# A change to a kernel

A Trainium2 kernel in raw Bass. Each change is traced through the code before it is run; then its result is given, and at the end why.

## The inputs

The reference program's inputs, by name, type and shape:

~~~text
x: float32 [8, 256, 128]
ctx_1024: float32 [8, 256, 128]
g_xattn: float32 [4]
g_ffn: float32 [4]
L0_xattn_igate_kernel: float32 [384, 4]
L0_xattn_igate_bias: float32 [4]
L0_xattn_fgate_kernel: float32 [384, 4]
L0_xattn_fgate_bias: float32 [4]
L0_xattn_rms_scale: float32 [32]
L0_ffn_router_w: float32 [128, 8]
L0_ffn_w1: float32 [8, 128, 512]
L0_ffn_b1: float32 [8, 512]
L0_ffn_w2: float32 [8, 512, 128]
L0_ffn_b2: float32 [8, 128]
L0_ffn_gamma: float32 [8, 128]
L0_ffn_beta: float32 [8, 128]
L1_xattn_Wq: float32 [128, 128]
L1_xattn_Wk: float32 [128, 128]
L1_xattn_Wv: float32 [128, 128]
L1_ffn_router_w: float32 [32, 128]
L1_ffn_router_bias: float32 [32]
L1_ffn_gate_w: float32 [32, 128, 128]
L1_ffn_up_w: float32 [32, 128, 128]
L1_ffn_down_w: float32 [32, 128, 128]
L1_ffn_sgate_w: float32 [512, 128]
L1_ffn_sup_w: float32 [512, 128]
L1_ffn_sdown_w: float32 [128, 512]
L2_xattn_Wq: float32 [128, 128]
L2_xattn_Wkv: float32 [16, 128]
L2_xattn_Wc: float32 [128, 128]
L2_ffn_q_w: float32 [128, 128]
L2_ffn_q_b: float32 [128]
L2_ffn_k_w: float32 [128, 64]
L2_ffn_k_b: float32 [64]
L2_ffn_v_w: float32 [128, 64]
L2_ffn_v_b: float32 [64]
L2_ffn_o_w: float32 [128, 128]
L2_ffn_o_b: float32 [128]
L2_ffn_router_w: float32 [128, 8]
L2_ffn_router_b: float32 [8]
L2_ffn_w1: float32 [8, 128, 256]
L2_ffn_b1: float32 [8, 256]
L2_ffn_w2: float32 [8, 256, 128]
L2_ffn_b2: float32 [8, 128]
L3_xattn_Wq: float32 [128, 128]
L3_xattn_bq: float32 [128]
L3_xattn_Wk: float32 [128, 128]
L3_xattn_bk: float32 [128]
L3_xattn_Wv: float32 [128, 128]
L3_xattn_bv: float32 [128]
L3_ffn_gate_w: float32 [8, 128]
L3_ffn_lb_bias: float32 [8]
L3_ffn_w1: float32 [8, 128, 128]
L3_ffn_w2: float32 [8, 128, 128]
L3_ffn_cfc: float32 [128, 128]
L3_ffn_cproj: float32 [128, 128]
~~~

## The kernel

This version passes the check below. Parts that the changes do not touch are left out, as marked.

~~~python
from contextlib import ExitStack
import numpy as np
import concourse.bass as bass
from concourse import mybir
F32 = mybir.dt.float32
F16 = mybir.dt.float16
BF16 = mybir.dt.bfloat16
U32 = mybir.dt.uint32
ALU = mybir.AluOpType
ACT = mybir.ActivationFunctionType
X_AXIS = mybir.AxisListType.X
P = 128
B, S, D = 8, 256, 128
N = B * S
T = N // P
CH = 512
NC_ = N // CH
TC = CH // P
BLK = 32
HG = P // BLK
SHIFT = 1024.0
NEG = -1e30
LN_EPS = 1e-5
class Steps:
    def __init__(self, sem):
        self.sem, self.n = sem, 0
    def inc(self, ins):
        ins.then_inc(self.sem, 1)
        self.n = self.n + 1
    def link(self, eng, ins):
        self.inc(ins)
        eng.wait_ge(self.sem, self.n)
class Ctx:
    pass
def layer_norm(nc, k, final_pool=None):
    k.ln_calls += 1
    c0 = k.ln_calls - 1
    with nc.Block() as block:
        @block.vector
        def _(dve):
            st = k.dve_steps
            for t in range(T):
                st.inc(nc.vector.bn_stats(k.stats[:, t, :], k.x[:, t, :]))
            dve.wait_ge(st.sem, st.n)
            for t in range(T):
                st.inc(nc.vector.bn_aggr(k.mv[:, t, :], k.stats[:, t, :]))
            dve.wait_ge(st.sem, st.n)
            nc.vector.tensor_scalar(k.std[:, :], k.mv[:, :, 1], LN_EPS, None, ALU.add).then_inc(k.ln_var, 1)
            dve.wait_ge(k.ln_std, c0 + 1)
            st.link(dve, nc.vector.reciprocal(k.rstd[:, :], k.std[:, :]))
            for t in range(T):
                nc.vector.tensor_scalar(k.xn[:, t, :], k.x[:, t, :], k.mv[:, t, 0:1], k.rstd[:, t:t + 1],
                                        ALU.subtract, ALU.mult).then_inc(k.ln_xn, 1)
        @block.tensor
        def _(pe):
            for t in range(T):
                pe.wait_ge(k.ln_xn, c0 * T + t + 1)
                nc.tensor.transpose(k.ps[:, t // TC, (t % TC) * P:(t % TC + 1) * P], k.xn[:, t, :],
                                    k.ident[:, :]).then_inc(k.ln_tp, 1)
        @block.scalar
        def _(act):
            act.wait_ge(k.ln_var, c0 + 1)
            nc.scalar.activation(k.std[:, :], k.std[:, :], ACT.Sqrt).then_inc(k.ln_std, 1)
            for c in range(NC_):
                act.wait_ge(k.ln_tp, c0 * T + TC * (c + 1))
                nc.scalar.activation(k.xnT[:, c * CH:(c + 1) * CH], k.ps[:, c, :], ACT.Copy)
def setup(nc, k):
    loads = [(k.x[:, :, :], k.d["x"].rearrange("(t p) d -> p t d", p=P)),
# ... lines 69 to 82 stand in the diff
            for t in range(T):
                nc.tensor.transpose(k.ps[:, t // TC, (t % TC) * P:(t % TC + 1) * P], k.attn[:, t, :],
                                    k.ident[:, :]).then_inc(k.ctx_tp, 1)
        @block.scalar
        def _(act):
            act.wait_ge(k.setup_in, 16 * len(loads))
            nc.scalar.activation(k.tanh_g[:, :], k.gates_raw[:, :], ACT.Tanh)
            for c in range(NC_):
                act.wait_ge(k.ctx_tp, TC * (c + 1))
# ... lines 92 to 98 stand in the diff
            nc.vector.tensor_copy(k.cmask[:, :], k.misc[:, 0:S + P])
            nc.vector.tensor_copy(k.identb[:, :], k.ident[:, :])
def mlstm(nc, k):
    NH, HD = 4, 32
    R = B * NH
    W3 = S + P
    SC = float(1.0 / np.sqrt(HD))
    wide = k.P4
    g_ = [k.misc[0:R, i * S:(i + 1) * S] for i in range(8)]
    f_, nf, ex, cs, a_, M_, nM, em = g_
    aT, emT = k.small[:, 0:2 * R].rearrange("p (t r) -> p t r", t=2), k.small[:, 64:64 + 2 * R].rearrange("p (t r) -> p t r", t=2)
    ss = k.small[:, 128:128 + T * NH]
    Vm = k.V[:, 0:T * NH * (HD + 1)].rearrange("p (t h e) -> p t h e", t=T, h=NH)
    wg = k.w["l0_gate"][:, :].rearrange("p (c n) -> p c n", c=3)
    gb = k.w["l0_gbias"]
    dT = [wide[:, i * W3:(i + 1) * W3] for i in range(2)]
    cT = [wide[:, (2 + i) * W3:(3 + i) * W3] for i in range(2)]
    nrm = wide[:, 4 * W3:4 * W3 + 64]
    rms = wide[:, 4 * W3 + 64:4 * W3 + 192]
    sq = wide[:, 4 * W3 + 192:4 * W3 + 448]
# ... lines 119 to 125 stand in the diff
        dve.wait_ge(s_o, NH * (b + 1))
        st.link(dve, nc.vector.tensor_tensor(n, o[:, :, :, HD], emT[:, :, NH * b:NH * b + NH], ALU.max))
        st.link(dve, nc.vector.tensor_scalar(n, n, 1e-6, None, ALU.add))
        st.link(dve, nc.vector.reciprocal(n, n))
        at = k.attn[:, 2 * b:2 * b + 2, :].rearrange("p t (h e) -> p t h e", h=NH)
        ins = nc.vector.tensor_tensor(at, o[:, :, :, 0:HD], n.unsqueeze(3).to_broadcast([P, 2, NH, HD]), ALU.mult)
        ins.then_inc(s_nrm, 1)
        dve.wait_ge(s_nrm, b + 1)
        st.link(dve, nc.vector.tensor_tensor(sq.rearrange("p (t e) -> p t e", t=2), k.attn[:, 2 * b:2 * b + 2, :],
                                             k.attn[:, 2 * b:2 * b + 2, :], ALU.mult))
        st.link(dve, nc.vector.tensor_reduce(ss[:, 2 * NH * b:2 * NH * (b + 1)],
                                             sq.rearrange("p (g e) -> p g e", e=HD), X_AXIS, ALU.add))
    with nc.Block() as block:
        @block.sync
        def _(sp):
            for t in range(T):
                sp.dma_start(Vm[:, t, :, 0:HD], k.d["ctx"][t * P:(t + 1) * P, :].rearrange("p (h e) -> p h e", h=NH)
                             ).then_inc(s_v, 16)
        @block.gpsimd
        def _(pool):
            nc.gpsimd.memset(Vm[:, :, :, HD:HD + 1], 1.0).then_inc(s_v, 1)
        @block.tensor
        def _(pe):
            pe.wait_ge(s_w, 1)
            out = k.ps[0:2 * R, 6, 0:S]
            for b in range(B):
                w0 = NH * (B - 1 - b)
                for c, src in ((0, k.xnT), (1, k.ctxT)):
                    mm = nc.tensor.matmul(out, wg[:, c, w0:w0 + 2 * R], src[:, b * S:(b + 1) * S],
                                          start=(b == 0 and c == 0), stop=(b == B - 1 and c == 1))
            mm.then_inc(s_g, 1)
            pe.wait_ge(s_f, 2)
            for i, src in enumerate((a_, em)):
                for t in range(2):
                    mm = nc.tensor.transpose(k.ps[:, 7, 64 * i + 32 * t:64 * i + 32 * t + 32],
                                             src[:, t * P:(t + 1) * P], k.ident[0:R, 0:R])
# ... lines 162 to 180 stand in the diff
                pe.wait_ge(s_c, r + 1)
                if h == 0 and b >= 2:
                    pe.wait_ge(s_nrm, b - 1)
                o = k.ps[:, 4 + b % 2, 0:2 * NH * (HD + 1)].rearrange("p (t h e) -> p t h e", t=2, h=NH)
                c = cT[r % 2]
                nc.tensor.matmul(o[:, 0, h, :], c[:, 0:P], Vm[:, 2 * b, h, :], start=True, stop=True)
# ... lines 187 to 192 stand in the diff
                    scores(r)
                if r:
                    weigh(r - 1)
# ... lines 196 to 201 stand in the diff
            act.wait_ge(s_ps, 1)
            st.link(act, nc.scalar.activation(ex[:, :], nf[:, :], ACT.Exp, scale=-1.0))
            nc.scalar.activation(cs[:, :], ex[:, :], ACT.Ln, bias=1.0).then_inc(s_ps, 1)
            act.wait_ge(s_f, 1)
            nc.scalar.activation(em[:, :], M_[:, :], ACT.Exp, scale=-1.0).then_inc(s_f, 1)
            act.wait_ge(s_tt, 1)
            for r in range(R):
                act.wait_ge(s_L, r + 1)
                if r >= 2:
                    act.wait_ge(s_c, r - 1)
                lg = k.ps[:, 2 + r % 2, :]
                nc.scalar.activation(dT[r % 2][:, 0:S], lg[:, 0:S], ACT.Exp, bias=aT[:, 0, r:r + 1])
                nc.scalar.activation(dT[r % 2][:, S:W3], lg[:, S:W3], ACT.Exp, bias=aT[:, 1, r:r + 1]).then_inc(s_d, 1)
            act.wait_ge(s_var, 1)
            nc.scalar.activation(ss, ss, ACT.Sqrt).then_inc(s_std, 1)
        @block.vector
# ... lines 218 to 223 stand in the diff
            st.link(dve, nc.vector.tensor_tensor_scan(cs[:, :], ex[:, :], k.zeros[0:R, 0:S], 0.0, ALU.add, ALU.add))
            st.link(dve, nc.vector.scalar_tensor_tensor(a_[:, :], k.ps[0:R, 6, 0:S], gb[0:R, 0:1], cs[:, :], ALU.add, ALU.subtract))
            st.link(dve, nc.vector.tensor_tensor_scan(nf[:, :], a_[:, :], a_[:, :], -3e38, ALU.max, ALU.max))
            nc.vector.tensor_tensor(M_[:, :], cs[:, :], nf[:, :], ALU.add).then_inc(s_f, 1)
            dve.wait_ge(s_f, 2)
            nc.vector.tensor_scalar(nM[:, :], nf[:, :], -1.0, None, ALU.mult).then_inc(s_f, 1)
            dve.wait_ge(s_tp, 1)
            nc.vector.tensor_copy(k.small[:, 0:128], k.ps[:, 7, 0:128]).then_inc(s_tt, 1)
            for r in range(R):
                b, h = divmod(r, NH)
                dve.wait_ge(s_st, r + 1)
                dve.wait_ge(s_d, r + 1)
                if r >= 2:
                    dve.wait_ge(s_o, r - 1)
                nc.vector.scalar_tensor_tensor(cT[r % 2][:, :], k.ps[:, r % 2, 0:W3], SC, dT[r % 2][:, :],
                                               ALU.mult, ALU.mult).then_inc(s_c, 1)
                if h == 0 and b:
                    normalise(dve, st, b - 1)
            normalise(dve, st, B - 1)
            st.link(dve, nc.vector.tensor_scalar(ss, ss, 1.0 / HD, 1e-6, ALU.mult, ALU.add))
            nc.vector.tensor_scalar(rms, k.w["l0_rms"][:, :], 1.0, None, ALU.add).then_inc(s_var, 1)
            dve.wait_ge(s_std, 1)
            st.link(dve, nc.vector.reciprocal(ss, ss))
            at = k.attn[:, :, :].rearrange("p t (h e) -> p t h e", h=NH)
            st.link(dve, nc.vector.tensor_tensor(at, at, ss.rearrange("p (t h) -> p t h", h=NH).unsqueeze(3).to_broadcast([P, T, NH, HD]), ALU.mult))
            st.link(dve, nc.vector.tensor_tensor(k.attn[:, :, :], k.attn[:, :, :], rms.unsqueeze(1).to_broadcast([P, T, D]), ALU.mult))
            st.link(dve, nc.vector.scalar_tensor_tensor(k.x[:, :, :], k.attn[:, :, :], k.tanh_g[:, 0:1], k.x[:, :, :], ALU.mult, ALU.add))
def aux_views(k, spec):
    out, at = {}, 0
    for name, width in spec:
        out[name] = k.aux[:, at:at + width]
        at += width
    return out
class Weights:
    LIFT = 2048.0
    STAGE = 1024
    def __init__(self, k, cfg):
        self.k, self.cfg = k, cfg
        E, self.nub, nf = cfg["E"], cfg["nub"], cfg["nf"]
        self.dn = E * nf * P
        self.up = E * self.nub * P
        half = k.big[:, self.dn:self.dn + self.up].bitcast(F16)
        self.hi, self.lo = half[:, 0:self.up], half[:, self.up:2 * self.up]
        self.experts = cfg["piece"]
        self.cols = self.experts * self.nub * P
        self.pieces = E // self.experts
        end = 16 * N // 2
        self.ring = [k.big[:, end - (i + 1) * self.STAGE:end - (i + 1) * self.STAGE + self.cols] for i in range(2)]
        assert self.pieces * self.experts == E and self.cols <= self.STAGE and self.dn + self.up <= end - 2 * self.STAGE
        self.s_in = [k.sem(f"{cfg['tag']}_piece_in{i}") for i in range(2)]
        self.s_hi, self.s_rest, self.s_done = [k.sem(f"{cfg['tag']}_piece_{n}") for n in ("hi", "rest", "split")]
    def load(self, sp, p):
        if p >= 2:
            sp.wait_ge(self.s_done, p - 1)
        sp.dma_start(self.ring[p % 2], self.k.d[self.cfg["tag"] + "_up"][:, p * self.cols:(p + 1) * self.cols]
                     ).then_inc(self.s_in[p % 2], 16)
    def split(self, nc, pool, p):
        cols, w = slice(p * self.cols, (p + 1) * self.cols), self.ring[p % 2]
        pool.wait_ge(self.s_in[p % 2], 16 * (p // 2 + 1))
        nc.gpsimd.tensor_copy(self.hi[:, cols], w).then_inc(self.s_hi, 1)
        pool.wait_ge(self.s_hi, p + 1)
        nc.gpsimd.tensor_tensor(w, w, self.hi[:, cols], ALU.subtract).then_inc(self.s_rest, 1)
        pool.wait_ge(self.s_rest, p + 1)
        nc.gpsimd.tensor_scalar(self.lo[:, cols], w, self.LIFT, None, ALU.mult).then_inc(self.s_done, 1)
    def down(self, e, f):
        at = (e * self.cfg["nf"] + f) * P
        return self.k.big[:, at:at + P]
    def up_cols(self, e, f):
        at = (e * self.nub + f) * P
        return slice(at, at + P)
def load_layer(nc, k, cfg, sp):
    tag, E, per = cfg["tag"], cfg["E"], cfg["nf"] * P
    width = k.d[tag + "_aux"].shape[1]
    sp.dma_start(k.aux[:, 0:width], k.d[tag + "_aux"]).then_inc(k.aux_in, 16)
    k.aux_n += 1
    k.w_n += 1
    for p in range(2):
        cfg["weights"].load(sp, p)
    for q in range(4):
        a, b = E * q // 4 * per, E * (q + 1) // 4 * per
        sp.dma_start(k.big[:, a:b], k.d[tag + "_dn"][:, a:b]).then_inc(k.w_in[q], 16)
def route(nc, k, cfg):
    tag, E, K = cfg["tag"], cfg["route_E"], cfg["K"]
    kind = cfg["route"]
    src = cfg["src"](k)
    a = aux_views(k, cfg["aux"])
    L = k.misc[:, 0:T * E].rearrange("p (t e) -> p t e", e=E)
    Lb = k.misc[:, 512:512 + T * E].rearrange("p (t e) -> p t e", e=E)
    eq = k.misc[:, 1024:1024 + T * E].rearrange("p (t e) -> p t e", e=E)
    tmp = k.misc[:, 1536:1536 + T * E].rearrange("p (t e) -> p t e", e=E)
# ... lines 314 to 316 left out
    one = k.small[:, 24 * T:25 * T]
    idx_i = k.idx_i[:, :].rearrange("p (t j) -> p t j", j=8)
    G = k.G[:, :, 0:E]
    gT = k.V[0:E, 0:N]
    s_mm, s_arg, s_exp, s_g, s_tp, s_ev, s_b = [k.sem(f"{tag}_r_{n}") for n in
# ... lines 322 to 324 left out
    s_xh = k.sem(f"{tag}_x_hi")
    with nc.Block() as block:
        @block.gpsimd
        def _(pool):
            weights.split(nc, pool, 0)
            pool.wait_ge(s_xh, 1)
            nc.gpsimd.tensor_tensor(k.xl, src, k.xh, ALU.subtract)
            weights.split(nc, pool, 1)
        @block.sync
        def _(sp):
            load_layer(nc, k, cfg, sp)
        @block.tensor
        def _(pe):
            pe.wait_ge(k.aux_in, 16 * k.aux_n)
            for t in range(T):
                mm = nc.tensor.matmul(k.ps[:, 7, t * E:(t + 1) * E], src[:, t * P:(t + 1) * P], a["router"],
# ... lines 341 to 353 left out
        def _(act):
            nc.scalar.activation(k.xh, src, ACT.Copy).then_inc(s_xh, 1)
            act.wait_ge(s_xh, 1)
            nc.scalar.activation(k.xs, k.xh, ACT.Copy, scale=1.0 / Weights.LIFT)
# ... lines 358 to 361 left out
            if has_bias_rows:
                act.wait_ge(s_tp, 1)
                nc.scalar.activation(gT, k.ps[0:E, 0:4, :].rearrange("p a b -> p (a b)"), ACT.Copy).then_inc(s_ev, 1)
                act.wait_ge(s_b, 1)
                nc.scalar.activation(k.attn[:, :, :], k.ps[:, 0:4, :].rearrange("p a (t d) -> p (a t) d", d=D), ACT.Copy)
        @block.vector
        def _(dve):
# ... lines 369 to 383 left out
            dve.wait_ge(st.sem, st.n)
            for t in range(T):
                st.inc(nc.vector.max_index(idx_i[:, t, :], top[:, t, :], pick[:, t, :]))
            dve.wait_ge(st.sem, st.n)
            st.link(dve, nc.vector.tensor_copy(idx, idx_i))
            def onehot(j):
                st.link(dve, nc.vector.tensor_tensor(eq, k.iota[:, 0:E].unsqueeze(1).to_broadcast([P, T, E]),
# ... lines 391 to 431 left out
def moe(nc, k, cfg):
# ... lines 433 to 436 left out
    src = cfg["src"](k)
# ... lines 438 to 442 left out
    Rs = [k.misc[:, i * CH:(i + 1) * CH].rearrange("p (t d) -> p t d", t=TC) for i in range(2)]
    xb = [k.misc[:, (2 + i) * CH:(3 + i) * CH].rearrange("p (t d) -> p t d", t=TC) for i in range(2)]
# ... lines 445 to 450 left out
    s_up, s_act, s_h, s_dn, s_cb, s_xb, s_R, s_var, s_rs, s_ch, s_ser = [k.sem(f"{tag}_{n}") for n in
# ... lines 452 to 460 left out
    with nc.Block() as block:
        @block.sync
        def _(sp):
            for p in range(2, weights.pieces):
                weights.load(sp, p)
        @block.tensor
        def _(pe):
            def chunk(c):
                for e in range(E + 1):
                    if e < E:
# ... lines 471 to 474 left out
                        for f in range(nub):
# ... lines 476 to 484 left out
                            terms = ((weights.hi, k.xh), (weights.hi, k.xl), (weights.lo, k.xs))
# ... lines 486 to 549 left out
        def _(dve):
# ... lines 551 to 554 left out
            def chunk(c):
# ... lines 556 to 632 left out
                if first(c):
                    size.append(st.n - base)
            chunks(dve, chunk)
def slot(e):
    return slice(e, e + 1)
CFG0 = dict(tag="l0f", E=8, route_E=8, K=2, nf=4, nub=4, piece=2, kind="gelu_ln", route="softmax_top", tanh=1,
            src=lambda k: k.xnT[:, :], gate_col=slot,
            aux=[("router", 8), ("b1", 32), ("gamma", 8 * D), ("b2", 8 * D), ("bias_rows", D)])
CFG1 = dict(tag="l1f", E=36, route_E=32, K=4, nf=1, nub=2, piece=4, kind="swiglu", route="softmax_all", tanh=3,
            guard=(ALU.max, 1e-12), src=lambda k: k.xnT[:, :], gate_col=slot,
            aux=[("router", 32), ("router_bias", 32)])
CFG2 = dict(tag="l2f", E=8, route_E=8, K=2, nf=2, nub=2, piece=4, kind="gelu", route="softmax_all", tanh=5,
            guard=(ALU.add, 1e-8), src=lambda k: k.xnT[:, :], gate_col=slot,
            aux=[("router", 8), ("router_bias", 8), ("b1", 16), ("bias_rows", D)])
CFG3 = dict(tag="l3f", E=9, route_E=8, K=2, nf=1, nub=1, piece=3, kind="relu2", route="sigmoid", tanh=7,
            src=lambda k: k.xnT[:, :], gate_col=slot,
# ... lines 649 to 656 left out
class Split:
    def __init__(self, k, tag, n_q, n_all, bias_q, bias_k, sign_q, sign_k, dest):
# ... lines 659 to 662 left out
        self.s_mm, self.s_hi, self.s_out = (k.sem(f"{tag}_{n}") for n in ("proj", "split_hi", "split"))
        self.hi = k.hi
        self.v = k.misc
# ... lines 666 to 673 left out
    def scalar(self, nc, act, i):
# ... lines 675 to 678 left out
        hi = self.hi[:, i % 2, :]
        if b is None:
            nc.scalar.activation(hi, self.bank(i), ACT.Copy).then_inc(self.s_hi, 1)
        else:
            col = b(i)
            nc.scalar.activation(hi, self.bank(i), ACT.Identity, bias=col)
            nc.scalar.activation(self.v[:, (i % 2) * CH:(i % 2 + 1) * CH], self.bank(i), ACT.Identity,
                                 bias=col).then_inc(self.s_hi, 1)
    def vector(self, nc, dve, i):
# ... lines 688 to 690 left out
        nc.vector.scalar_tensor_tensor(self.dest(i), self.hi[:, i % 2, :], self.sign[self.side(i)], v, ALU.mult,
                                       ALU.add).then_inc(self.s_out, 1)
def attention(nc, k, cfg):
    tag, kd, dv, scale, mqa = cfg["tag"], cfg["kd"], cfg["dv"], cfg["scale"], cfg["mqa"]
    src_q, src_k = k.xnT, (k.xnT if cfg["self"] else k.ctxT)
# ... lines 696 to 704 left out
    KZ = k.big[:, :].bitcast(F16).rearrange("p (g j n) -> p g j n", g=4, j=HG)
# ... lines 706 to 714 left out
    s_kz, s_v, s_vc, s_ones = [k.sem(f"{tag}_{n}") for n in ("k_zeroed", "v", "v_copied", "ones")]
    s_place = [k.sem(f"{tag}_k_placed{n}") for n in range(2)]
    sel = cfg.get("select")
    if sel:
        hooks = sel(nc, k, cfg, sp_, V)
    with nc.Block() as block:
        @block.gpsimd
        def _(pool):
            n0 = KG * HG * N // 2
            nc.gpsimd.memset(V[:, :, :, dv:dv + 1], 1.0).then_inc(s_ones, 1)
            nc.gpsimd.memset(k.big[:, 0:n0 // 2], 0.0).then_inc(s_kz, 1)
            pool.wait_ge(s_kz, 2)
            for j in range(HG):
                nc.gpsimd.memset(KZ[BLK * j:BLK * j + 2, 0:KG, j, :], SHIFT).then_inc(s_kz, 1)
        @block.tensor
        def _(pe):
# ... lines 731 to 735 left out
            if sel:
# ... lines 737 to 753 left out
        def _(act):
            for i in range(nq):
                sp_.scalar(nc, act, i)
            if sel:
# ... lines 758 to 762 left out
            for q in range(NC_):
                act.wait_ge(s_v, TC * (q + 1))
                pv = k.ps[:, 4 + q % 3, :].rearrange("p (t n) -> p t n", t=TC)
                for t in range(TC):
                    ins = nc.scalar.activation(V[:, TC * q + t, :, 0:dv], pv[:, t, 0:VH * dv].rearrange("p (h e) -> p h e", h=VH), ACT.Copy)
                ins.then_inc(s_vc, 1)
        @block.vector
        def _(dve):
            n0 = KG * HG * N // 2
            nc.vector.memset(k.big[:, n0 // 2:n0], 0.0).then_inc(s_kz, 1)
            for i in range(nq):
                sp_.vector(nc, dve, i)
            if sel:
# ... lines 776 to 782 left out
        def _(sp):
            sp.wait_ge(s_kz, 2 + HG)
            for g in range(KG):
                sp.wait_ge(sp_.s_out, nq + NC_ * (g + 1))
                for j in range(HG):
                    r = slice(BLK * j + 2, BLK * j + BLK)
                    sp.dma_start(KZ[r, g, j, :], k.Kst[r, g % 2, :]).then_inc(s_place[g % 2], 16)
            for g in range(min(KG, 2)):
                sp.wait_ge(s_place[g], 16 * HG * (KG // 2 if KG > 1 else 1))
    s_mx, s_rd, s_hi, s_nm, s_mt, s_qa, s_st, s_ex, s_pv, s_no, s_rc, s_oc, s_oz, s_vg = [k.sem(f"{tag}_{n}") for n in
# ... lines 793 to 799 left out
    TP = k.ps[:, 7, S:2 * S].rearrange("p (t j r) -> p t j r", t=2, r=BLK)
# ... lines 801 to 816 left out
    with nc.Block() as block:
# ... lines 818 to 829 left out
        def _(pe):
# ... lines 831 to 869 left out
            def weigh(b, g, hc):
# ... lines 871 to 878 left out
                for t in range(2):
                    for jj in range(2):
                        j = 2 * hc + jj
                        mm = nc.tensor.matmul(OUTT[BLK * j:BLK * j + dv + 1, :],
                                              VG[g % 2][:, t, 0 if mqa else j, :],
                                              pr[:, jj, t, :], start=(t == 0), stop=(t == 1), skip_group_check=True)
# ... lines 885 to 903 left out
        def _(act):
            def step(b, g):
                b1, g1 = back(b, g, 1)
                b2, g2 = back(b, g, 2)
                for hc in range(2):
                    if hc and live(b2):
# ... lines 910 to 912 left out
                        nc.scalar.activation(OT[:, g2 % 2, :], OUTT, ACT.Copy).then_inc(s_oc, 1)
# ... lines 914 to 923 left out
        def _(dve):
# ... lines 925 to 929 left out
            def parts(b, g):
                nm = k.NM[:, g % 2, :, :].rearrange("p t (j r) -> p t j r", r=BLK)
# ... lines 932 to 973 left out
def select_kv(nc, k, cfg, split, V):
# ... lines 975 to 978 left out
    OH = [k.misc[:, i * S:(i + 1) * S] for i in range(4)]
    top, idx = k.small[:, 64:72], k.small[:, 72:80]
    s_qf, s_qc, s_sc, s_oh, s_km, s_kc, s_tm, s_tc, s_mv, s_vc = [k.sem(f"{tag}_{n}") for n in
# ... lines 982 to 984 left out
    def pe_part(pe):
        for c in range(NC_):
            nc.tensor.matmul(k.ps[:, 4 + c, :], k.w["l2x_full"][:, :], k.xnT[:, c * CH:(c + 1) * CH], start=True,
# ... lines 988 to 1016 left out
        for t in range(T):
# ... lines 1018 to 1020 left out
            nc.tensor.matmul(k.ps[:, 4 + t % 2, 0:S], qpT[:, t * P:(t + 1) * P], k.ctxT[:, b * S:(b + 1) * S],
# ... lines 1022 to 1024 left out
            nc.tensor.matmul(k.ps[:, 7, 0:KW], k.ctxT[:, t * P:(t + 1) * P], k.w["l2x_k"][:, :], start=True,
# ... lines 1026 to 1029 left out
    def act_part(act):
        for c in range(NC_):
            act.wait_ge(s_qf, c + 1)
            nc.scalar.activation(qpT[:, c * CH:(c + 1) * CH], k.ps[:, 4 + c, :], ACT.Copy).then_inc(s_qc, 1)
        def pick(b):
# ... lines 1035 to 1037 left out
            nc.scalar.activation(OHT[b % 2].rearrange("p m l -> p (m l)"), k.ps[:, 6, :], ACT.Copy).then_inc(s_tc, 1)
            act.wait_ge(s_mv, b + 1)
            nc.scalar.activation(V[:, 2 * b:2 * b + 2, 0, 0:8], k.ps[:, 2 + b % 2, 0:16].rearrange(
                "p (t e) -> p t e", t=2), ACT.Copy).then_inc(s_vc, 1)
            if b % 2:
                split.scalar(nc, act, nq + b // 2)
        for t in range(T):
            act.wait_ge(s_km, t + 1)
            nc.scalar.activation(kv[:, t, :], k.ps[:, 7, 0:KW], ACT.Copy).then_inc(s_kc, 1)
# ... lines 1047 to 1049 left out
    def dve_part(dve):
        st = k.dve_steps
        idx_i = k.idx_i[:, 0:8]
        for t in range(T):
# ... lines 1054 to 1060 left out
            nc.vector.tensor_scalar(OH[t % 4], k.iota[:, :], idx[:, 0:1], None, ALU.is_equal).then_inc(s_oh, 1)
# ... lines 1062 to 1066 left out
def turn_attn(nc, k, width, dst, s_tp):
# ... lines 1068 to 1071 left out
    def act_part(act, done):
        for c in range(NC_):
            act.wait_ge(s_tp, TC * (c + 1))
            nc.scalar.activation(dst[:, c * CH:(c + 1) * CH], k.ps[0:width, c, :], ACT.Copy).then_inc(done, 1)
    return pe_part, act_part
def project_out(nc, k, cfg):
    s_tp, s_cp, s_mm = [k.sem(f"{cfg['tag']}_o_{n}") for n in ("tp", "copied", "mm")]
    pe_turn, act_turn = turn_attn(nc, k, P, k.xnT, s_tp)
    with nc.Block() as block:
        @block.tensor
        def _(pe):
            pe_turn(pe)
            for t in range(T):
                if t % TC == 0:
                    pe.wait_ge(s_cp, t // TC + 1)
                nc.tensor.matmul(k.ps[:, 4 + t // TC, (t % TC) * P:(t % TC + 1) * P], k.xnT[:, t * P:(t + 1) * P],
                                 k.w["l2x_c"][:, :], start=True, stop=True).then_inc(s_mm, 1)
        @block.scalar
        def _(act):
            act_turn(act, s_cp)
        @block.vector
        def _(dve):
            for c in range(NC_):
                dve.wait_ge(s_mm, TC * (c + 1))
                xs = k.x[:, TC * c:TC * (c + 1), :]
                nc.vector.scalar_tensor_tensor(xs, k.ps[:, 4 + c, :].rearrange("p (t d) -> p t d", d=D),
                                               k.tanh_g[:, 4:5], xs, ALU.mult, ALU.add)
def project_latent(nc, k, cfg):
    s_tp, s_cp, s_mm = [k.sem(f"{cfg['tag']}_o_{n}") for n in ("tp", "copied", "mm")]
    LAT = NHEAD * cfg["dv"]
    aoT = k.V[0:LAT, 0:N]
    pe_turn, act_turn = turn_attn(nc, k, LAT, aoT, s_tp)
    with nc.Block() as block:
        @block.tensor
        def _(pe):
            pe_turn(pe)
            for c in range(NC_):
                pe.wait_ge(s_cp, c + 1)
                nc.tensor.matmul(k.ps[:, 4 + c, :], k.w["l2m_o"][0:LAT, :], aoT[:, c * CH:(c + 1) * CH], start=True,
                                 stop=True).then_inc(s_mm, 1)
        @block.scalar
        def _(act):
            act_turn(act, s_cp)
            for c in range(NC_):
                act.wait_ge(s_mm, c + 1)
                nc.scalar.activation(k.xnT[:, c * CH:(c + 1) * CH], k.ps[:, 4 + c, :], ACT.Identity,
                                     bias=k.w["l2m_ob"][:, 0:1])
A2 = dict(tag="l2x", kd=8, dv=8, scale=float(1 / np.sqrt(8.0)), mqa=True, self=False, select=select_kv, finish=project_out)
A2M = dict(tag="l2m", kd=4, dv=4, scale=0.5, mqa=False, self=True, finish=project_latent)
A1 = dict(tag="l1x", kd=8, dv=8, scale=float(1 / np.sqrt(8.0)), mqa=False, self=False, add=2)
A3 = dict(tag="l3x", kd=8, dv=8, scale=float(1 / np.sqrt(128.0)), mqa=False, self=False, add=6)
def attend(cfg):
    return lambda nc, k: attention(nc, k, cfg)
def program(nc, d, out, stages=99):
    with ExitStack() as ctx:
        k = Ctx()
        k.d = d
        k.ln_calls = 0
        def sb(name, shape, dt=F32):
            return ctx.enter_context(nc.sbuf_tensor(name, shape, dt))
        def sem(name):
            return ctx.enter_context(nc.semaphore(name))
        stage_sems = []
        def stage_sem(name):
            handle = nc.alloc_semaphore(name=name)
            stage_sems.append(handle)
            return handle
        def retire_stage_sems():
            with nc.Block() as block:
                @block.gpsimd
                def _(pool):
                    for handle in stage_sems:
                        nc.gpsimd.sem_clear(handle)
            for handle in stage_sems:
                nc.release_semaphore(handle)
            stage_sems.clear()
        k.sem = stage_sem
        k.x, k.xn = sb("x", [P, T, D]), sb("xn", [P, T, D])
        k.xnT, k.ctxT = sb("xnT", [P, N]), sb("ctxT", [P, N])
        k.attn = sb("attn", [P, T, D])
        k.V = sb("V", [P, T * 16 * 9])
        k.Qs = sb("Qs", [P, 4, N], F16)
        k.Kst = sb("Kst", [P, 2, N], F16)
        k.big = sb("big", [P, 16 * N // 2])
        k.P4 = sb("P4", [P, 4 * 1024])
        k.misc = sb("misc", [P, 2048])
        k.small = sb("small", [P, 512])
        k.zeros = sb("zeros", [P, S])
        k.Qaug = sb("Qaug", [P, 2, S], F16)
        k.OT = sb("OT", [P, 2, S])
        k.NM = sb("NM", [P, 2, 2, P], F16)
        k.stats, k.mv = sb("stats", [P, T, 6]), sb("mv", [P, T, 2])
# ... lines 1164 to 1170 stand in the diff
        k.aux = k.Qs[:, :, :].rearrange("p g n -> p (g n)").bitcast(F32)
        half = k.Kst[:, :, :]
        k.xh, k.xl = half[:, 0, :], half[:, 1, :]
        k.xs = k.Qs[:, 3, :]
        k.hi = sb("hi", [P, 2, CH], F16)
        k.junk, k.pjunk = sb("junk", [P, 8]), sb("pjunk", [P, 8])
        k.iota = sb("iota", [P, S])
        k.consts = sb("consts", [P, 8])
        k.gates_raw, k.tanh_g = sb("gates_raw", [P, 8]), sb("tanh_g", [P, 8])
# ... lines 1180 to 1186 stand in the diff
        setup(nc, k)
        plan = STAGES[:stages]
        for n, stage in enumerate(plan):
            if n and n % 4 == 0:
                retire_stage_sems()
            layer_norm(nc, k)
            stage(nc, k)
        with nc.Block() as block:
            @block.sync
            def _(sp):
                sp.dma_start(out.rearrange("(t p) d -> p t d", p=P), k.x[:, :, :]).then_inc(k.out_done, 16)
                sp.wait_ge(k.out_done, 16)
SMALL_WEIGHTS = ["l0_gate", "l0_gbias", "l0_rms", "ones", "l1x_q", "l1x_k", "l1x_v", "l3x_q", "l3x_k", "l3x_v", "l3x_b", "l3x_bv",
                 "l2m_q", "l2m_k", "l2m_v", "l2m_b", "l2m_bv", "l2m_o", "l2m_ob", "l2x_q", "l2x_k", "l2x_full", "l2x_c"]
def latent_ffn(nc, k):
    attention(nc, k, A2M)
    ffn(CFG2)(nc, k)
STAGES = [mlstm, ffn(CFG0), attend(A1), ffn(CFG1), attend(A2), latent_ffn, attend(A3), ffn(CFG3)]
def constants():
    c = {}
    c["ident"] = np.eye(P, dtype=np.float32)
    c["identh"] = np.eye(P, dtype=np.float16)
    key, qry = np.arange(P)[:, None], np.arange(P)[None, :]
    tri = np.where(qry < key, NEG, 0.0)
    c["cmask"] = np.concatenate([tri, np.zeros((P, P)), tri], 1).astype(np.float32)
    c["iota"] = np.broadcast_to(np.arange(S, dtype=np.float32), (P, S)).copy()
    sel = np.zeros((32, 32, P), np.float32)
    sel[np.arange(32), np.arange(32)] = 1.0
    c["sel32"] = sel.reshape(32, 32 * P)
    cons = np.zeros((P, 8), np.float32)
    row = np.arange(P) % BLK - 2
    for i, (kd, lo) in enumerate(((8, 2), (8, 1), (4, 2), (4, 1))):
        cons[:, i] = np.where((row >= lo * kd) & (row < (lo + 1) * kd), -1.0, 0.0)
    c["consts"] = cons
    return c
def layouts(i):
    o = {}
    f = lambda a: np.ascontiguousarray(a, dtype=np.float32)
    o["x"], o["ctx"] = f(i["x"]).reshape(N, D), f(i["ctx_1024"]).reshape(N, D)
    g = np.stack([f(i["g_xattn"]), f(i["g_ffn"])], 1).reshape(1, 8)
    o["g_all"] = np.repeat(g, P, 0)
    w = np.zeros((P, 3, 92), np.float32)
    for n, name in enumerate(("igate", "fgate")):
        w[:, :, 28 + 32 * n:32 + 32 * n] = f(i[f"L0_xattn_{name}_kernel"]).reshape(3, D, 4).transpose(1, 0, 2)
    o["l0_gate"] = w.reshape(P, 3 * 92)
    b = np.zeros((P, 2), np.float32)
    for n, name in enumerate(("igate", "fgate")):
        b[0:32, n] = np.tile(f(i[f"L0_xattn_{name}_bias"]), 8)
    o["l0_gbias"] = b
    o["l0_rms"] = np.broadcast_to(np.tile(f(i["L0_xattn_rms_scale"]), 4), (P, D)).copy()
    def rows(a):
        return np.concatenate([f(a), np.zeros((P - a.shape[0], a.shape[1]), np.float32)], 0)
    def spread(a):
        return np.repeat(f(a).reshape(1, -1), P, 0)
    def hidden_cols(a):
        return f(a).reshape(-1, P).T
    def tile_rows(a):
        e, ff, dd = a.shape
        return f(a).reshape(e, ff // P, P, dd).transpose(2, 0, 1, 3).reshape(P, e, -1)
    def cat(*parts):
        return np.concatenate(parts, 2).reshape(P, -1)
    tr = lambda a: f(a).transpose(2, 0, 1)
    o["l0f_aux"] = np.concatenate([f(i["L0_ffn_router_w"]), hidden_cols(i["L0_ffn_b1"]), spread(i["L0_ffn_gamma"]),
                                   spread(i["L0_ffn_b2"]), rows(i["L0_ffn_beta"])], 1)
    o["l0f_up"], o["l0f_dn"] = cat(f(i["L0_ffn_w1"]).transpose(1, 0, 2)), cat(tile_rows(i["L0_ffn_w2"]))
    o["l1f_aux"] = np.concatenate([f(i["L1_ffn_router_w"]).T, spread(i["L1_ffn_router_bias"])], 1)
    four = lambda a: f(a).reshape(4, P, D)
    o["l1f_up"] = cat(*(np.concatenate([tr(x), tr(four(y))], 1) for x, y in (
        (i["L1_ffn_gate_w"], i["L1_ffn_sgate_w"]), (i["L1_ffn_up_w"], i["L1_ffn_sup_w"]))))
    o["l1f_dn"] = cat(np.concatenate([tr(i["L1_ffn_down_w"]),
                                      f(i["L1_ffn_sdown_w"]).T.reshape(4, P, D).transpose(1, 0, 2)], 1))
    o["l2f_aux"] = np.concatenate([f(i["L2_ffn_router_w"]), spread(i["L2_ffn_router_b"]), hidden_cols(i["L2_ffn_b1"]),
                                   rows(i["L2_ffn_b2"])], 1)
    o["l2f_up"], o["l2f_dn"] = cat(f(i["L2_ffn_w1"]).transpose(1, 0, 2)), cat(tile_rows(i["L2_ffn_w2"]))
    o["l3f_aux"] = np.concatenate([f(i["L3_ffn_gate_w"]).T, spread(i["L3_ffn_lb_bias"])], 1)
    o["l3f_up"], o["l3f_dn"] = [cat(np.concatenate([tr(x), f(y).T[:, None, :]], 1)) for x, y in (
        (i["L3_ffn_w1"], i["L3_ffn_cfc"]), (i["L3_ffn_w2"], i["L3_ffn_cproj"]))]
    def blocks(a, kd):
        a = f(a).reshape(a.shape[0], -1, kd)
        z = np.zeros(a.shape[:2] + (BLK,), np.float32)
# ... lines 1267 to 1285 left out
def kernel(**inputs):
# ... lines 1287 to 1294 left out
    out = nc.dram_tensor("out_x", (N, D), F32, kind="ExternalOutput").ap()
# ... lines 1296 to 1298 left out
~~~

## The check

Each version is built for the chip and then run in the instruction-level simulator with its race detector on. The run must end, and the outputs must be finite and agree with the reference within bounds. A version can fail by a data race, a semaphore race, a deadlock, NaN or inf, wrong values, a read of memory that it has not written, or a refusal by the build. The simulator fills memory that was never written with NaN and refuses most reads of bytes that still belong to an earlier tile. The race detector takes semaphore waits and drains, with what follows from them, as order. Queue order serves between TensorE's matmuls and transposes, except in the row-tile case below; on another engine it does not order a compute instruction's write after an earlier compute instruction's read, whatever the distance. It also counts as data races, when nothing orders them, two engines on one PSUM bank and 32-partition quadrant, reads included; two matmuls from different row tiles of one tiling mode into one bank and quadrant; and two Pool instructions in which different Q7 cores both read or both write the same 16 partitions, the cores being counted from each operand's start partition. A wait on an engine's compute instruction covers its earlier compute instructions. Most reads of SBUF or PSUM bytes last written under another tensor's name are refused, padding included.

## Change 1, to the kernel above

~~~diff
--- before.py
+++ after.py
@@ -69,14 +69,16 @@
              (k.ident[:, :], k.d["ident"]), (k.gates_raw[:, :], k.d["g_all"]),
              (k.attn[:, :, :], k.d["ctx"].rearrange("(t p) d -> p t d", p=P)),
              (k.identh[:, :], k.d["identh"]), (k.consts[:, :], k.d["consts"]),
-             (k.misc[:, 0:S + P], k.d["cmask"]), (k.iota[:, :], k.d["iota"]),
-             (k.sel32[:, :], k.d["sel32"])]
+             (k.misc[:, 0:S + P], k.d["cmask"]), (k.iota[:, :], k.d["iota"])]
     loads += [(k.w[n][:], k.d[n]) for n in k.w]
+    loads.append((k.sel32[:, :], k.d["sel32"]))
     with nc.Block() as block:
         @block.sync
         def _(sp):
-            for dst, src in loads:
+            for dst, src in loads[:-1]:
                 sp.dma_start(dst, src).then_inc(k.setup_in, 16)
+            sp.wait_ge(k.sel_zero, 1)
+            sp.dma_start(*loads[-1]).then_inc(k.setup_in, 16)
         @block.tensor
         def _(pe):
             pe.wait_ge(k.setup_in, 16 * len(loads))
@@ -92,7 +94,10 @@
                 nc.scalar.activation(k.ctxT[:, c * CH:(c + 1) * CH], k.ps[:, c, :], ACT.Copy)
         @block.gpsimd
         def _(pool):
+            nc.gpsimd.memset(k.sel[:, :], 0.0).then_inc(k.sel_zero, 1)
             nc.gpsimd.memset(k.NM[:, :, :, :], 0.0)
+            nc.gpsimd.memset(k.keys[:, :], 0.0)
+            nc.gpsimd.memset(k.misc[:, 6 * S:7 * S], 0.0)
         @block.vector
         def _(dve):
             dve.wait_ge(k.setup_in, 16 * len(loads))
@@ -119,7 +124,12 @@
     s_w, s_g, s_ps, s_f, s_tp, s_st, s_L, s_d, s_c, s_o, s_nrm, s_v, s_var, s_std = [
         k.sem("l0_" + n) for n in ("gate_w", "gate_mm", "gate_act", "gate_dve", "gate_tp", "scores", "logdecay",
                                    "decay", "weighted", "out", "normed", "values", "var", "std")]
-    s_tt = k.sem("l0_gate_cols")
+    s_tt, s_keys = k.sem("l0_gate_cols"), k.sem("l0_keys")
+    nM_rows = k.misc[:, 6 * S:7 * S]
+    keys = k.keys.rearrange("p (h n) -> p h n", h=NH)
+    def copy_keys(h, copy):
+        hs = slice(HD * h, HD * h + HD)
+        copy(keys[hs, h, :], k.ctxT[hs, :]).then_inc(s_keys, 1)
     def normalise(dve, st, b):
         o = k.ps[:, 4 + b % 2, 0:2 * NH * (HD + 1)].rearrange("p (t h e) -> p t h e", t=2, h=NH)
         n = nrm[:, 0:2 * NH].rearrange("p (t h) -> p t h", t=2)
@@ -162,19 +172,18 @@
             mm.then_inc(s_tp, 1)
             def scores(r):
                 b, h = divmod(r, NH)
-                hs = slice(HD * h, HD * h + HD)
                 if r >= 2:
                     pe.wait_ge(s_c, r - 1)
                 st, lg = k.ps[:, r % 2, :], k.ps[:, 2 + r % 2, :]
-                nc.tensor.matmul(st[:, 0:S], k.ctxT[hs, b * S:b * S + P], k.xnT[hs, b * S:(b + 1) * S], start=True, stop=True)
-                nc.tensor.matmul(st[:, S:W3], k.ctxT[hs, b * S + P:(b + 1) * S], k.xnT[hs, b * S + P:(b + 1) * S],
+                nc.tensor.matmul(st[:, 0:S], keys[:, h, b * S:b * S + P], k.xnT[:, b * S:(b + 1) * S], start=True, stop=True)
+                nc.tensor.matmul(st[:, S:W3], keys[:, h, b * S + P:(b + 1) * S], k.xnT[:, b * S + P:(b + 1) * S],
                                  start=True, stop=True).then_inc(s_st, 1)
                 if r >= 2:
                     pe.wait_ge(s_d, r - 1)
                 nc.tensor.matmul(lg[:, 0:W3], k.identb[:, :], k.cmask[:, :], start=True, stop=False, skip_group_check=True)
-                sel = k.sel32[:, r * P:(r + 1) * P]
-                nc.tensor.matmul(lg[:, 0:S], sel, nM[:, :], start=False, stop=False, skip_group_check=True)
-                nc.tensor.matmul(lg[:, S:W3], sel, nM[:, P:S], start=False, stop=True,
+                sel = k.sel[:, r * P:(r + 1) * P]
+                nc.tensor.matmul(lg[:, 0:S], sel, nM_rows[:, :], start=False, stop=False, skip_group_check=True)
+                nc.tensor.matmul(lg[:, S:W3], sel, nM_rows[:, P:S], start=False, stop=True,
                                  skip_group_check=True).then_inc(s_L, 1)
             def weigh(r):
                 b, h = divmod(r, NH)
@@ -187,6 +196,7 @@
                 nc.tensor.matmul(o[:, 1, h, :], c[:, P:S], Vm[:, 2 * b, h, :], start=True, stop=False)
                 nc.tensor.matmul(o[:, 1, h, :], c[:, S:W3], Vm[:, 2 * b + 1, h, :], start=False, stop=True).then_inc(s_o, 1)
             pe.wait_ge(s_f, 3)
+            pe.wait_ge(s_keys, NH)
             pe.wait_ge(s_v, 16 * T + 1)
             for r in range(R + 1):
                 if r < R:
@@ -196,6 +206,8 @@
         @block.scalar
         def _(act):
             st = k.act_steps
+            for h in (0, 1):
+                copy_keys(h, lambda dst, src: nc.scalar.activation(dst, src, ACT.Copy))
             act.wait_ge(s_g, 1)
             st.link(act, nc.scalar.activation(f_[:, :], k.ps[R:2 * R, 6, 0:S], ACT.Identity, bias=gb[0:R, 1:2]))
             nc.scalar.activation(nf[:, :], f_[:, :], ACT.Abs).then_inc(s_ps, 1)
@@ -218,6 +230,8 @@
         def _(dve):
             st = k.dve_steps
             nc.vector.tensor_tensor(wg[:, 1], wg[:, 1], wg[:, 2], ALU.add).then_inc(s_w, 1)
+            for h in (2, 3):
+                copy_keys(h, nc.vector.tensor_copy)
             st.link(dve, nc.vector.memset(k.zeros[0:R, 0:S], 0.0))
             dve.wait_ge(s_ps, 2)
             st.link(dve, nc.vector.scalar_tensor_tensor(ex[:, :], f_[:, :], 0.0, cs[:, :], ALU.min, ALU.subtract))
@@ -1164,7 +1178,8 @@
         k.std, k.rstd = sb("std", [P, T]), sb("rstd", [P, T])
         k.ident, k.identh, k.identb = sb("ident", [P, P]), sb("identh", [P, P], F16), sb("identb", [P, P], BF16)
         k.cmask = sb("cmask", [P, S + P], BF16)
-        k.sel32 = k.big[0:32, 0:32 * P]
+        k.sel32, k.sel = k.big[0:32, 0:32 * P], k.big[:, 0:32 * P]
+        k.keys = k.big[:, 32 * P:32 * P + 4 * N]
         k.G = sb("G", [P, T, 36])
         k.idx_i = sb("idx_i", [P, 8 * T], U32)
         k.acc = sb("acc", [P, CH])
@@ -1180,7 +1195,7 @@
         k.ps = ctx.enter_context(nc.psum_tensor("ps", [P, 8, CH], F32))
         k.w = {n: sb("w_" + n, list(d[n].shape)) for n in SMALL_WEIGHTS}
         k.ln_var, k.ln_std, k.ln_xn, k.ln_tp = sem("ln_var"), sem("ln_std"), sem("ln_xn"), sem("ln_tp")
-        k.setup_in, k.ctx_tp, k.out_done = sem("setup_in"), sem("ctx_tp"), sem("out_done")
+        k.setup_in, k.sel_zero, k.ctx_tp, k.out_done = sem("setup_in"), sem("sel_zero"), sem("ctx_tp"), sem("out_done")
         k.aux_in, k.w_in = sem("aux_in"), [sem(f"w_in{q}") for q in range(4)]
         k.aux_n = k.w_n = 0
         k.dve_steps, k.act_steps = Steps(sem("dve_steps")), Steps(sem("act_steps"))
~~~

### Trace

Step 1. The hunks in diff order.
- `setup` loads: the `sel32` pair moves to the end of `loads`. `sync` issues `loads[:-1]`, waits `k.sel_zero` for 1, then issues the last load.
- `setup` Pool: memsets of `k.sel` (incrementing `sel_zero`), `k.keys` and `misc[:, 6*S:7*S]`.
- `mlstm` head: semaphore `s_keys`, views `nM_rows` and `keys`, helper `copy_keys`.
- `scores(r)`: score matmuls go from 32 rows of `ctxT`/`xnT` to 128 rows of `keys[:, h]`/`xnT`; the decay matmuls go from 32 rows to 128 rows of `sel`/`nM_rows`. Banks 0 to 3.
- PE: an added wait `s_keys >= NH`.
- ACT copies heads 0 and 1; DVE copies heads 2 and 3.
- `program`: `k.sel` is `big[:, 0:4096]`, `k.keys` is `big[:, 4096:12288]`; one more semaphore.

Step 2. Are the views in bounds and disjoint? `big` has `16 * N // 2` = 16384 columns. `sel` covers 0..4095. `keys` has 4·2048 = 8192 columns, 4096..12287. There is no overlap and no new tensor, so SBUF does not grow. `k.keys.rearrange("p (h n) -> p h n", h=4)` gives n = 2048, matching `ctxT[hs, :]`.

Step 3. Does the load count still close? The list has the same number of entries as before, with `sel32` last. `sync` issues len−1 of them and then one more, each adding 16. PE, ACT and DVE wait for `16 * len(loads)`, the total of all increments, so no partial mix of DMA completions can meet it. `sp.dma_start(*loads[-1])` unpacks destination and source in the right order.

Step 4. Can the `sel_zero` wait hang? The Pool body in `setup` has no wait, and its first instruction carries the increment. `sel_zero` goes 0 to 1 once, so `sync` proceeds and the final 16 arrives.

Step 5. Is the zeroing of `sel` ordered against the DMA over rows 0..31? Both write `big[0:32, 0:4096]`. The increment is attached to the memset, and the Trainium skill's GPSIMD reference says a writing instruction completes when the data has landed in SBUF from all eight cores. The DMA is issued after the wait. Rows 0..31 end with the selector and rows 32..127 with zero, all under the name `big`.

Step 6. Do the other Pool memsets collide? The `keys` columns are touched by nobody else in `setup`. `misc[:, 1536:1792]` lies outside `misc[:, 0:384]`, which the `cmask` DMA fills and DVE reads. The four memsets are on disjoint bytes and all start at partition 0, so a given Q7 core serves the same partitions in each. SBUF is legal for Pool.

Step 7. Three of those memsets carry no semaphore. Who orders them before `mlstm`? They are in the `nc.Block()` of `setup`; a `layer_norm` block and then the `mlstm` block follow. The kernel's data flow across blocks rests on the block boundary: ACT writes `ctxT` in `setup` without an increment and PE reads it in `mlstm`; ACT's last `xnT` write in `layer_norm` likewise has none. The boundary therefore orders engine completions, Pool's included. `layer_norm` touches `stats`, `mv`, `std`, `rstd`, `xn`, `xnT` and PSUM, but not `misc` or `big`.

Step 8. Is `nM_rows` the same storage as `nM`? `g_` is unpacked as `f_, nf, ex, cs, a_, M_, nM, em`; `nM` is index 6, columns 6·256..7·256 of rows 0..31. `nM_rows` is those columns on all rows. Do other gate writes dirty rows 32..127? Every `g_` view is `misc[0:R]` with R = 32, so those rows stay zero. DVE's write of `nM` carries the third `s_f` increment, and PE has `pe.wait_ge(s_f, 3)` before its loop. Zero times zero on rows 32..127 adds nothing, with no NaN.

Step 9. The `keys` content. For h = 0, `hs` = 0..31; h = 1: 32..63; h = 2: 64..95; h = 3: 96..127. Block h has `ctxT` on its own 32 rows and zeros elsewhere. At r = 0, b = 0, h = 0: `keys[:, 0, 0:128]` against `xnT[:, 0:256]`; the 96 foreign rows contribute 0 times a finite normalised value. At r = 17, b = 4, h = 1: columns 1024..1151 and 1152..1279. At r = 31, b = 7, h = 3: columns 1792..1919 and 1920..2047. The products equal the old 32-row dot products. All rows of `xnT` are written by `layer_norm`.

Step 10. Is `s_keys` sound? ACT adds 2 and DVE adds 2, total 4 = NH. PE waits for exactly 4 before the first `scores`, so all four copies are complete, in whichever order they interleave. `copy` returns the instruction in both forms: the lambda returns the `activation`, and `nc.vector.tensor_copy` returns its own. Could the wait close a cycle? ACT's copies precede `act.wait_ge(s_g, 1)`, and DVE's follow the `s_w` instruction, which has no wait. Neither needs PE.

Step 11. Neighbours of the copies. On ACT they read `ctxT` and write `keys`; the next instruction reads PSUM bank 6 after `s_g`. On DVE the preceding add writes `wg`, and the following memset writes `zeros`; no bytes are shared. The gate matmuls only read `ctxT`, so reads meet reads. ACT and DVE write different partitions and different columns. Start partitions 0, 32, 64 and 96, fp32 on both sides, are plain SBUF operands, and each DVE copy has one input.

Step 12. PSUM. Score outputs remain `st[:, 0:256]` and `st[:, 256:384]` in bank r % 2, guarded by `s_c`; `lg` remains in bank 2 + r % 2, guarded by `s_d`. Both score matmuls use `start=True` on disjoint columns; the second clears bits but not data, and nothing accumulates onto the first. In `lg`, `start=True` covers 0:384, then 0:256 and 256:384 accumulate. With K = 128 everywhere in these groups, no two row tiles meet in a bank. The remaining 32-row transposes all use rows 0..31 and bank 7, so none of them is a different row tile.

Step 13. Does later use of `big` race with these reads? `load_layer` fills it inside the `route` block of the next stage, after the `mlstm` block ends. Semaphore space: one permanent and one stage semaphore more. The full count cannot be formed because lists are left out, but the printed groups for four stages come to somewhat over a hundred, below the 256 on the core, of which some are reserved.

Step 14. Weighing. The riskiest new access is PE reading rows 32..127 of `nM_rows` and the zero part of `keys`, whose memsets have no increment. It is closed by the end of the `with nc.Block() as block:` in `setup`, together with `pe.wait_ge(s_keys, NH)` for the copies and `sp.wait_ge(k.sel_zero, 1)` for the selector. No fault was met; the forecast is that the version passes.

Verdict before the run: it passes the check (chance of passing: 92 in 100).

### Result

The version passed the check.

## Why change 1 passed

A near version failed with a data race:

~~~text
RaceCondition: Serialization hazard (Pool instruction with Q7 core 2 writing SBUF partitions 32-47 then Pool instruction with Q7 core 0 writing SBUF partitions 32-47): the earlier instruction is Pool instruction #5 and engine Pool is only synchronized with Pool instructions through #4 when the current instruction issues; two Q7 cores both reading, or both writing, the same 16 SBUF partitions at the same time can corrupt data and hang the Pool engine (seen on trn2 hardware). Make the Pool engine wait for the earlier instruction's completion before it issues the current one.
Earlier instruction:
I-117 :  PL Memset out=[dt.float16@NM_set:[[512, 128], [1, 512]]] mode=Const constant=0 
[cut]
~~~

From that version to this one:

~~~diff
--- before.py
+++ after.py
@@ -70,12 +70,14 @@
              (k.attn[:, :, :], k.d["ctx"].rearrange("(t p) d -> p t d", p=P)),
              (k.identh[:, :], k.d["identh"]), (k.consts[:, :], k.d["consts"]),
-             (k.misc[:, 0:S + P], k.d["cmask"]), (k.iota[:, :], k.d["iota"]),
-             (k.sel32[:, :], k.d["sel32"])]
+             (k.misc[:, 0:S + P], k.d["cmask"]), (k.iota[:, :], k.d["iota"])]
     loads += [(k.w[n][:], k.d[n]) for n in k.w]
+    loads.append((k.sel32[:, :], k.d["sel32"]))
     with nc.Block() as block:
         @block.sync
         def _(sp):
-            for dst, src in loads:
+            for dst, src in loads[:-1]:
                 sp.dma_start(dst, src).then_inc(k.setup_in, 16)
+            sp.wait_ge(k.sel_zero, 1)
+            sp.dma_start(*loads[-1]).then_inc(k.setup_in, 16)
         @block.tensor
         def _(pe):
@@ -93,7 +95,6 @@
         @block.gpsimd
         def _(pool):
+            nc.gpsimd.memset(k.sel[:, :], 0.0).then_inc(k.sel_zero, 1)
             nc.gpsimd.memset(k.NM[:, :, :, :], 0.0)
-            for lo, hi in ((BLK, 2 * BLK), (2 * BLK, P)):
-                nc.gpsimd.memset(k.big[lo:hi, 0:BLK * P], 0.0)
             nc.gpsimd.memset(k.keys[:, :], 0.0)
             nc.gpsimd.memset(k.misc[:, 6 * S:7 * S], 0.0)
@@ -1195,5 +1196,5 @@
         k.w = {n: sb("w_" + n, list(d[n].shape)) for n in SMALL_WEIGHTS}
         k.ln_var, k.ln_std, k.ln_xn, k.ln_tp = sem("ln_var"), sem("ln_std"), sem("ln_xn"), sem("ln_tp")
-        k.setup_in, k.ctx_tp, k.out_done = sem("setup_in"), sem("ctx_tp"), sem("out_done")
+        k.setup_in, k.sel_zero, k.ctx_tp, k.out_done = sem("setup_in"), sem("sel_zero"), sem("ctx_tp"), sem("out_done")
         k.aux_in, k.w_in = sem("aux_in"), [sem(f"w_in{q}") for q in range(4)]
         k.aux_n = k.w_n = 0
~~~

The easiest place to break was the zeroing of selector rows 32..127. Rows 0..31 come from a DMA, which invites Pool memsets that start lower down.

The near version did this with `nc.gpsimd.memset(k.big[lo:hi, 0:BLK * P], 0.0)`, first for 32:64. Pool cores are counted from the operand's start partition, a rule that the check states and that the message's core 0 on partitions 32-47 shows. Core 2 therefore wrote partitions 32-47 in the `NM` memset, which starts at 0. Core 0 wrote the same partitions in the next Pool instruction. The message names `NM_set` as the earlier memset; the later one is likely `big[32:64]`. No Pool wait stood between them.

Here `nc.gpsimd.memset(k.sel[:, :], 0.0)` covers all 128 partitions. All four Pool memsets in `setup` start at partition 0, so each core keeps its own 16 partitions.

The full-height memset now also covers rows 0..31, which the DMA fills. `.then_inc(k.sel_zero, 1)` with `sp.wait_ge(k.sel_zero, 1)` orders the DMA after it. The Trainium skill's GPSIMD reference says a Pool write completes once its data has landed in SBUF. Dropping that wait was not run. The simulator pass proves nothing about the chip.

The trace in hindsight. The forecast was right. Step 6 decided it, by noting that the four memsets "all start at partition 0, so a given Q7 core serves the same partitions in each"; step 5 closed the overlap with the DMA.

Step 13 is false for the group that gains `s_keys`: "the printed groups for four stages come to somewhat over a hundred". The first four stages print 16 + 24 + 23 + 24 = 87; only the last four print more, 36 + 50 + 23 + 24 = 133. Both are below the 256 on the core, of which some are reserved, though left-out lines may add some.

Step 7 inferred the block boundary's ordering from other unincremented writes. The result settles this for the simulator, along with the semaphore space.

To carry over. When Pool memsets are added next to others without waits, check that their start partitions assign each 16-partition group to the same Q7 core; when one is widened over bytes that a DMA fills, check the completion wait before that DMA.
